# A change to a kernel

A Trainium2 kernel in Tile. Each change is traced through the code before it is run; then its result is given, and at the end why.

## The inputs

The reference program's inputs, by name, type and shape:

~~~text
x: float32 [4, 1024, 512]
ctx_1024: float32 [4, 1024, 512]
L0_xattn_Wq: float32 [512, 512]
L0_xattn_Wk: float32 [512, 512]
L0_xattn_Wv: float32 [512, 512]
L0_xattn_bv: float32 [512]
L0_xattn_Wo: float32 [512, 512]
L0_xattn_bo: float32 [512]
L0_ffn_controller: float32 [512, 32, 4]
L0_ffn_f1: float32 [512, 32, 4, 32]
L0_ffn_bias: float32 [32, 4, 32]
L0_ffn_f2: float32 [32, 4, 32, 512]
~~~

## The kernel

This version passes the check below.

~~~python
import math
from collections import deque
from contextlib import ExitStack
import concourse.bass as bass
import concourse.tile as tile
from concourse import mybir
from concourse.bass import ds, ts
from concourse.masks import make_identity
from concourse._compat import with_exitstack
F32 = mybir.dt.float32
BF16 = mybir.dt.bfloat16
AF = mybir.ActivationFunctionType
ALU = mybir.AluOpType
AX = mybir.AxisListType
PSUM = bass.MemoryType.PSUM
P = 128
EPS = 1e-5
NEG = -3.0e38
def layernorm_stats(nc, pool, x, n, eps_exp):
    stats = pool.tile([P, n, 6], F32, tag="ln_stats", name="ln_stats")
    mv = pool.tile([P, n, 2], F32, tag="ln_mv", name="ln_mv")
    rstd = pool.tile([P, n], F32, tag="ln_rstd", name="ln_rstd")
    for i in range(n):
        nc.vector.bn_stats(stats[:, i, :], x[:, i, :])
        nc.vector.bn_aggr(mv[:, i, :], stats[:, i, :])
    nc.vector.tensor_scalar_add(rstd, mv[:, :, 1], EPS)
    nc.gpsimd.tensor_tensor(rstd, rstd, eps_exp[:, :n], ALU.pow)
    return mv, rstd
@with_exitstack
def attention_phase(ctx: ExitStack, tc, consts, x, ctxT, wqT, wkT, wvT, bv, woT, bo, x2_dram):
    nc = tc.nc
    ident, ident16, mhalf = consts
    B, D, S = ctxT.shape
    H, HD = 16, 32
    NC = D // P
    NT = S // P
    HT = NT // 2
    HS = S // 2
    scale = 1.0 / math.sqrt(HD)
    wpool = ctx.enter_context(tc.tile_pool(name="attn_w", bufs=1))
    cpool = ctx.enter_context(tc.tile_pool(name="attn_ctx", bufs=2))
    kvpool = ctx.enter_context(tc.tile_pool(name="attn_kv", bufs=2))
    qpool = ctx.enter_context(tc.tile_pool(name="attn_q", bufs=2))
    ppool = ctx.enter_context(tc.tile_pool(name="attn_p", bufs=3))
    spool = ctx.enter_context(tc.tile_pool(name="attn_small", bufs=4))
    opool = ctx.enter_context(tc.tile_pool(name="attn_out", bufs=2))
    ps_s = ctx.enter_context(tc.tile_pool(name="ps_s", bufs=2, space=PSUM))
    ps_t = ctx.enter_context(tc.tile_pool(name="ps_t", bufs=2, space=PSUM))
    ps_av = ctx.enter_context(tc.tile_pool(name="ps_av", bufs=1, space=PSUM))
    ps_m = ctx.enter_context(tc.tile_pool(name="ps_m", bufs=1, space=PSUM))
    weights = {}
    def load_weight(key, src):
        w = wpool.tile([P, NC, D], F32, tag=f"w_{key}", name=f"w_{key}")
        nc.sync.dma_start(w, src.rearrange("(c p) n -> p c n", p=P))
        weights[key] = w
    x_t = x.rearrange("b (h t p) d -> b h p t d", p=P, t=HT)
    def load_x(b, half):
        xt = qpool.tile([P, HT, D], F32, tag="xt", name=f"xt_{b}_{half}")
        nc.sync.dma_start(xt, x_t[b, half])
        return xt
    def load_ctx(b, half):
        ct = cpool.tile([P, NC, HS], F32, tag="ct", name=f"ct_{b}_{half}")
        nc.sync.dma_start(ct, ctxT[b, :, ts(half, HS)].rearrange("(c p) t -> p c t", p=P))
        return ct
    xt0 = load_x(0, 0)
    load_weight("k", wkT)
    ct0 = load_ctx(0, 0)
    load_weight("v", wvT)
    load_weight("q", wqT)
    bv_sb = wpool.tile([P, D], F32, tag="bv", name="bv_sb")
    nc.sync.dma_start(bv_sb, bv.partition_broadcast(P))
    bo_sb = wpool.tile([P, D], F32, tag="bo", name="bo_sb")
    nc.sync.dma_start(bo_sb, bo.partition_broadcast(P))
    load_weight("o", woT)
    masks = []
    for name, base in (("first", 0), ("strict", -1)):
        m = wpool.tile([P, P], BF16, tag=f"mask_{name}", name=f"mask_{name}")
        nc.gpsimd.memset(m, 0.0)
        nc.gpsimd.affine_select(
            out=m, in_=m, compare_op=ALU.is_ge, fill=NEG, base=base,
            pattern=[[-(P + 2), P]], channel_multiplier=P + 1,
        )
        masks.append(m)
    kv = {}
    def kv_steps(b, first_ct=None):
        def begin():
            kT = kvpool.tile([P, NC, S], F32, tag="kT", name=f"kT_{b}")
            v = kvpool.tile([P, NT, D], F32, tag="v", name=f"v_{b}")
            cts = [first_ct if first_ct is not None else load_ctx(b, 0), load_ctx(b, 1)]
            kv[b] = (kT, v, cts)
        def k_step(half, hc):
            kT, _, cts = kv[b]
            pk = ps_m.tile([P, 512], F32, tag="pm", name=f"pk_{b}_{half}_{hc}")
            for c in range(NC):
                nc.tensor.matmul(
                    pk, lhsT=weights["k"][:, c, ts(hc, P)], rhs=cts[half][:, c, :],
                    start=(c == 0), stop=(c == NC - 1),
                )
            nc.vector.tensor_copy(kT[:, hc, ts(half, HS)], pk)
        def v_step(half, t):
            _, v, cts = kv[b]
            pv = ps_m.tile([P, 512], F32, tag="pm", name=f"pv_{b}_{half}_{t}")
            for c in range(NC):
                nc.tensor.matmul(
                    pv, lhsT=cts[half][:, c, ts(t, P)], rhs=weights["v"][:, c, :],
                    start=(c == 0), stop=(c == NC - 1),
                )
            nc.vector.tensor_tensor(v[:, half * HT + t, :], pv, bv_sb, ALU.add)
        steps = [begin]
        for half in range(2):
            steps += [lambda half=half, hc=hc: k_step(half, hc) for hc in range(NC)]
            steps += [lambda half=half, t=t: v_step(half, t) for t in range(HT)]
        return steps
    qs = {}
    def q_steps(b, half, xt=None):
        def begin():
            t = load_x(b, half) if xt is None else xt
            mv, rstd = layernorm_stats(nc, spool, t, HT, mhalf)
            xnT = qpool.tile([P, NC, HS], F32, tag="xnT", name=f"xnT_{b}_{half}", bufs=1)
            qT = qpool.tile([P, NC, HS], F32, tag="qT", name=f"qT_{b}_{half}")
            qs[b, half] = (t, mv, rstd, xnT, qT)
        def n_step(i):
            t, mv, rstd, xnT, _ = qs[b, half]
            xn = qpool.tile([P, D], F32, tag="xn", name=f"xn_{b}_{half}_{i}")
            nc.vector.tensor_scalar(
                xn, t[:, i, :], mv[:, i, 0:1], rstd[:, i : i + 1], ALU.subtract, ALU.mult
            )
            px = ps_m.tile([P, NC, P], F32, tag="pm", name=f"px_{b}_{half}_{i}")
            for c in range(NC):
                nc.tensor.transpose(px[:, c, :], xn[:, ts(c, P)], ident)
            nc.vector.tensor_copy(xnT[:, :, ts(i, P)], px)
        def q_step(hc):
            _, _, _, xnT, qT = qs[b, half]
            pq = ps_m.tile([P, 512], F32, tag="pm", name=f"pq_{b}_{half}_{hc}")
            for c in range(NC):
                nc.tensor.matmul(
                    pq, lhsT=weights["q"][:, c, ts(hc, P)], rhs=xnT[:, c, :],
                    start=(c == 0), stop=(c == NC - 1),
                )
            nc.scalar.activation(qT[:, hc, :], pq, AF.Copy, scale=scale)
        steps = [begin]
        steps += [lambda i=i: n_step(i) for i in range(HT)]
        steps += [lambda hc=hc: q_step(hc) for hc in range(NC)]
        return steps
    def softmax_rows(b, half, i, h):
        kT, qT = kv[b][0], qs[b, half][4]
        it = half * HT + i
        w = (it + 1) * P
        hc, r = h // 4, ds((h % 4) * HD, HD)
        tag = f"{b}_{it}_{h}"
        sc = ps_s.tile([P, S], F32, tag="sc", name=f"sc_{tag}")
        for c0 in range(0, w, 512):
            n = min(512, w - c0)
            last = c0 + n == w
            nc.tensor.matmul(
                sc[:, ds(c0, n)], lhsT=qT[r, hc, ts(i, P)], rhs=kT[r, hc, ds(c0, n)],
                start=True, stop=not last,
            )
        nc.tensor.matmul(
            sc[:, ds(it * P, P)], lhsT=ident16, rhs=masks[0 if it == 0 else 1],
            start=False, stop=True,
        )
        nm = spool.tile([P, 1], F32, tag="nm", name=f"nm_{tag}")
        nc.vector.tensor_reduce(nm, sc[:, :w], AX.X, ALU.max, negate=True)
        pr = ppool.tile([P, S], F32, tag="pr", name=f"pr_{tag}")
        rs = spool.tile([P, 1], F32, tag="rs", name=f"rs_{tag}")
        nc.scalar.activation(pr[:, :w], sc[:, :w], AF.Exp, bias=nm, scale=1.0, accum_out=rs)
        rr = spool.tile([P, 1], F32, tag="rr", name=f"rr_{tag}")
        nc.vector.reciprocal(rr, rs)
        nc.vector.tensor_scalar_mul(pr[:, :w], pr[:, :w], rr)
        return pr
    def weigh_values(b, half, i, h, pr, av):
        v = kv[b][1]
        it = half * HT + i
        r = ds((h % 4) * HD, HD)
        tag = f"{b}_{it}_{h}"
        pT = ppool.tile([P, NT, P], F32, tag="pT", name=f"pT_{tag}")
        for j0 in range(0, it + 1, 4):
            n = min(4, it + 1 - j0)
            pt = ps_t.tile([P, 4, P], F32, tag="pt", name=f"pt_{tag}_{j0}")
            for j in range(n):
                nc.tensor.transpose(pt[:, j, :], pr[:, ts(j0 + j, P)], ident)
            if h % 4 == 0:
                nc.vector.tensor_copy(pT[:, ds(j0, n), :], pt[:, :n, :])
            else:
                nc.scalar.copy(pT[:, ds(j0, n), :], pt[:, :n, :])
        for j in range(it + 1):
            nc.tensor.matmul(
                av[r, h // 4, :], lhsT=v[:, j, ts(h, HD)], rhs=pT[:, j, :],
                start=(j == 0), stop=(j == it),
            )
    def finish_rows(b, half, i, av):
        xt = qs[b, half][0]
        it = half * HT + i
        tag = f"{b}_{it}"
        atT = opool.tile([P, NC, P], F32, tag="atT", name=f"atT_{tag}")
        nc.scalar.copy(atT, av)
        po = ps_m.tile([P, 512], F32, tag="pm", name=f"po_{tag}")
        for c in range(NC):
            nc.tensor.matmul(
                po, lhsT=atT[:, c, :], rhs=weights["o"][:, c, :],
                start=(c == 0), stop=(c == NC - 1),
            )
        x2 = opool.tile([P, D], F32, tag="x2", name=f"x2_{tag}")
        nc.vector.tensor_tensor(x2, po, bo_sb, ALU.add)
        nc.gpsimd.tensor_tensor(x2, x2, xt[:, i, :], ALU.add)
        nc.gpsimd.dma_start(x2_dram[ds(b * S + it * P, P), :], x2)
    def prepare_steps(u):
        b, half = divmod(u, 2)
        steps = kv_steps(b) if half == 0 else []
        return steps + q_steps(b, half)
    for step in kv_steps(0, ct0) + q_steps(0, 0, xt0):
        step()
    behind = deque()
    for u in range(2 * B):
        b, half = divmod(u, 2)
        ahead = deque(prepare_steps(u + 1) if u + 1 < 2 * B else [])
        n_ahead, at_head = len(ahead), 0
        for i in range(HT):
            av = ps_av.tile([P, NC, P], F32, tag="av", name=f"av_{u}_{i}")
            for h in range(H):
                pr = softmax_rows(b, half, i, h)
                if len(behind) == 2:
                    behind.popleft()()
                def values(b=b, half=half, i=i, h=h, pr=pr, av=av):
                    weigh_values(b, half, i, h, pr, av)
                    if h == H - 1:
                        finish_rows(b, half, i, av)
                behind.append(values)
                at_head += 1
                while ahead and (n_ahead - len(ahead)) * HT * H < at_head * n_ahead:
                    ahead.popleft()()
    while behind:
        behind.popleft()()
@with_exitstack
def ffn_phase(ctx: ExitStack, tc, consts, x2_dram, ctrl, f1, biasT, f2, tie, out, y_dram):
    nc = tc.nc
    ident, _, mhalf = consts
    N, D = x2_dram.shape
    ES, F, T = 128, 32, 32
    G = N // T
    NT = N // P
    NC = D // P
    NQ = ES // 4
    GH = G // 2
    keep = ctx.enter_context(tc.tile_pool(name="ffn_keep", bufs=1))
    permT = keep.tile([ES, N], F32, tag="permT", name="permT")
    inner = keep.tile([P, NQ, G], F32, tag="inner", name="inner")
    bias_sb = keep.tile([P, NQ], F32, tag="bias", name="bias_sb")
    nc.sync.dma_start(bias_sb, biasT)
    with ExitStack() as first:
        rows = first.enter_context(tc.tile_pool(name="ffn_rows", bufs=1))
        xn = rows.tile([P, NT, D], F32, tag="xn2", name="xn2")
        perm = rows.tile([P, NT, ES], F32, tag="perm", name="perm")
        with ExitStack() as routing:
            rpool = routing.enter_context(tc.tile_pool(name="ffn_route", bufs=2))
            rw = routing.enter_context(tc.tile_pool(name="ffn_route_w", bufs=1))
            ps_x = routing.enter_context(tc.tile_pool(name="ps_x", bufs=3, space=PSUM))
            ps_l = routing.enter_context(tc.tile_pool(name="ps_l", bufs=2, space=PSUM))
            ctrl_sb = rw.tile([P, NC, ES], F32, tag="ctrl", name="ctrl_sb")
            nc.sync.dma_start(ctrl_sb, ctrl.rearrange("(c p) e -> p c e", p=P))
            tie_sb = rw.tile([P, T], F32, tag="tie", name="tie_sb")
            nc.sync.dma_start(tie_sb, tie)
            NB = 4
            for q in range(NT // NB):
                xt = rpool.tile([P, NB, D], F32, tag="xt", name=f"xt2_{q}")
                nc.sync.dma_start(
                    xt, x2_dram[ts(q, NB * P), :].rearrange("(t p) d -> p t d", p=P)
                )
                mv, rstd = layernorm_stats(nc, rpool, xt, NB, mhalf)
                xnT = rpool.tile([P, NC, NB * P], F32, tag="xnT", name=f"xnT2_{q}")
                for i in range(NB):
                    t = q * NB + i
                    nc.vector.tensor_scalar(
                        xn[:, t, :], xt[:, i, :], mv[:, i, 0:1], rstd[:, i : i + 1],
                        ALU.subtract, ALU.mult,
                    )
                    px = ps_x.tile([P, NC, P], F32, tag="px", name=f"px2_{t}")
                    for c in range(NC):
                        nc.tensor.transpose(px[:, c, :], xn[:, t, ts(c, P)], ident)
                    nc.scalar.copy(xnT[:, :, ts(i, P)], px)
                pl = ps_l.tile([ES, NB * P], F32, tag="pl", name=f"pl_{q}")
                for c in range(NC):
                    nc.tensor.matmul(
                        pl, lhsT=ctrl_sb[:, c, :], rhs=xnT[:, c, :],
                        start=(c == 0), stop=(c == NC - 1),
                    )
                ng = NB * P // T
                lg = rpool.tile([ES, ng, T], F32, tag="lg", name=f"lg_{q}")
                nc.vector.tensor_tensor(
                    lg, pl.rearrange("e (g t) -> e g t", t=T),
                    tie_sb.unsqueeze(1).to_broadcast([ES, ng, T]), ALU.add,
                )
                mx = rpool.tile([ES, ng], F32, tag="mx", name=f"mx_{q}")
                nc.vector.tensor_reduce(mx, lg, AX.X, ALU.max)
                nc.vector.tensor_tensor(
                    permT[:, ts(q, NB * P)].rearrange("e (g t) -> e g t", t=T), lg,
                    mx.unsqueeze(2).to_broadcast([ES, ng, T]), ALU.is_equal,
                )
                pp = ps_x.tile([P, NB, ES], F32, tag="px", name=f"pp_{q}")
                for i in range(NB):
                    nc.tensor.transpose(pp[:, i, :], permT[:, ts(q * NB + i, P)], ident)
                nc.scalar.copy(perm[:, ts(q, NB), :], pp)
        dpool = first.enter_context(tc.tile_pool(name="ffn_disp", bufs=2))
        f1pool = first.enter_context(tc.tile_pool(name="ffn_f1", bufs=4))
        ps_d = first.enter_context(tc.tile_pool(name="ps_d", bufs=4, space=PSUM))
        ps_i = first.enter_context(tc.tile_pool(name="ps_i", bufs=4, space=PSUM))
        TH = NT // 2
        QB = NQ // 4
        for half in range(2):
            pis = [
                ps_i.tile([P, QB, GH], F32, tag="pi", name=f"pi_{half}_{k}") for k in range(4)
            ]
            for c in range(NC):
                f1s = []
                for k in range(4):
                    f1k = f1pool.tile([P, QB * P], F32, tag="f1", name=f"f1_{half}_{c}_{k}")
                    nc.sync.dma_start(f1k, f1[ts(c, P), ts(k, QB * P)])
                    f1s.append(f1k)
                disp = dpool.tile([P, ES, GH], F32, tag="disp", name=f"disp_{half}_{c}")
                disp_v = disp.rearrange("p e (t r) -> p r t e", r=4)
                for tb in range(TH // 4):
                    pds = [
                        ps_d.tile([P, 4, ES], F32, tag="pd", name=f"pd_{half}_{c}_{tb}_{r}")
                        for r in range(4)
                    ]
                    for i in range(4):
                        t = half * TH + tb * 4 + i
                        for r in range(4):
                            nc.tensor.matmul(
                                pds[r][:, i, :],
                                lhsT=xn[ts(r, T), t, ts(c, P)],
                                rhs=perm[ts(r, T), t, :],
                                start=True, stop=True,
                            )
                    for r in range(4):
                        dst = disp_v[:, r, ts(tb, 4), :]
                        if r % 2 == 0:
                            nc.vector.tensor_copy(dst, pds[r])
                        else:
                            nc.scalar.copy(dst, pds[r])
                for k in range(4):
                    for q in range(QB):
                        for j in range(4):
                            es = (k * QB + q) * 4 + j
                            nc.tensor.matmul(
                                pis[k][ts(j, F), q, :],
                                lhsT=f1s[k][:, ds((q * 4 + j) * F, F)],
                                rhs=disp[:, es, :],
                                start=(c == 0 and q == 0), stop=(c == NC - 1),
                                skip_group_check=True,
                            )
            for k in range(4):
                for q in range(QB):
                    nq = k * QB + q
                    nc.scalar.activation(
                        inner[:, nq, ts(half, GH)], pis[k][:, q, :], AF.Relu,
                        bias=bias_sb[:, nq : nq + 1],
                    )
    with ExitStack() as second:
        f2pool = second.enter_context(tc.tile_pool(name="ffn_f2", bufs=2))
        ypool = second.enter_context(tc.tile_pool(name="ffn_y", bufs=3))
        gpool = second.enter_context(tc.tile_pool(name="ffn_g", bufs=4))
        xpool = second.enter_context(tc.tile_pool(name="ffn_x", bufs=3))
        ps_y = second.enter_context(tc.tile_pool(name="ps_y", bufs=6, space=PSUM))
        ps_o = second.enter_context(tc.tile_pool(name="ps_o", bufs=2, space=PSUM))
        for qb in range(NQ // 8):
            f2b = f2pool.tile([P, 8, D], F32, tag="f2", name=f"f2_{qb}")
            nc.sync.dma_start(f2b, f2[ts(qb, 8 * P), :].rearrange("(q p) d -> p q d", p=P))
            for qi in range(8):
                q = qb * 8 + qi
                y = ypool.tile([G, 4, D], F32, tag="y", name=f"y_{q}")
                for j in range(4):
                    py = ps_y.tile([G, D], F32, tag="py", name=f"py_{q}_{j}")
                    nc.tensor.matmul(
                        py, lhsT=inner[ts(j, F), q, :], rhs=f2b[ts(j, F), qi, :],
                        start=True, stop=True,
                    )
                    if j % 2 == 0:
                        nc.vector.tensor_copy(y[:, j, :], py)
                    else:
                        nc.scalar.copy(y[:, j, :], py)
                nc.gpsimd.dma_start(y_dram[:, ts(q, 4), :], y)
        for t in range(NT):
            yg = gpool.tile([ES, 4, D], F32, tag="yg", name=f"yg_{t}")
            nc.sync.dma_start(yg, y_dram[ts(t, 4), :, :].rearrange("g e d -> e g d"))
            xt = xpool.tile([P, D], F32, tag="xr", name=f"xr_{t}")
            nc.sync.dma_start(xt, x2_dram[ts(t, P), :])
            po = ps_o.tile([P, D], F32, tag="po", name=f"po2_{t}")
            for r in range(4):
                nc.tensor.matmul(
                    po[ts(r, T), :], lhsT=permT[:, ds(t * P + r * T, T)], rhs=yg[:, r, :],
                    start=True, stop=True,
                )
            ot = xpool.tile([P, D], F32, tag="ot", name=f"ot_{t}")
            nc.vector.tensor_tensor(ot, po, xt, ALU.add)
            nc.gpsimd.dma_start(out[ts(t, P), :], ot)
@with_exitstack
def xattn_ffn(ctx: ExitStack, tc, x, ctxT, wqT, wkT, wvT, bv, woT, bo, ctrl, f1, biasT, f2, tie, out):
    nc = tc.nc
    B, S, D = x.shape
    N = B * S
    cpool = ctx.enter_context(tc.tile_pool(name="consts", bufs=1))
    dram = ctx.enter_context(tc.tile_pool(name="scratch", bufs=1, space=bass.MemoryType.DRAM))
    ident = cpool.tile([P, P], F32, tag="ident", name="ident")
    make_identity(nc, ident)
    ident16 = cpool.tile([P, P], BF16, tag="ident16", name="ident16")
    nc.vector.tensor_copy(ident16, ident)
    mhalf = cpool.tile([P, 4], F32, tag="mhalf", name="mhalf")
    nc.gpsimd.memset(mhalf, -0.5)
    consts = (ident, ident16, mhalf)
    x2_dram = dram.tile([N, D], F32, tag="x2d", name="x2_dram")
    y_dram = dram.tile([N // 32, 128, D], F32, tag="yd", name="y_dram")
    attention_phase(tc, consts, x, ctxT, wqT, wkT, wvT, bv, woT, bo, x2_dram)
    ffn_phase(tc, consts, x2_dram, ctrl, f1, biasT, f2, tie, out, y_dram)
def kernel(**inputs):
    import numpy as np
    import concourse.bacc as bacc
    from concourse.bass_utils import run_bass_kernel_spmd
    a = {k.replace("L0_", ""): np.asarray(v) for k, v in inputs.items()}
    B, S, D = a["x"].shape
    tie = np.arange(32, dtype=np.float32) * (np.float32(1e-6) / np.float32(31))
    arrays = {
        "x": a["x"],
        "ctxT": a["ctx_1024"].transpose(0, 2, 1),
        "wqT": a["xattn_Wq"].T,
        "wkT": a["xattn_Wk"].T,
        "wvT": a["xattn_Wv"].T,
        "bv": a["xattn_bv"],
        "woT": a["xattn_Wo"].T,
        "bo": a["xattn_bo"],
        "ctrl": a["ffn_controller"].reshape(D, 128),
        "f1": a["ffn_f1"].reshape(D, 4096),
        "biasT": a["ffn_bias"].reshape(32, 128).T,
        "f2": a["ffn_f2"].reshape(4096, D),
        "tie": np.broadcast_to(tie, (128, 32)),
    }
    arrays = {f"in_{k}_dram": np.ascontiguousarray(v) for k, v in arrays.items()}
    nc = bacc.Bacc("TRN2", target_bir_lowering=False, num_devices=1)
    args = [
        nc.dram_tensor(k, v.shape, mybir.dt.from_np(v.dtype), kind="ExternalInput").ap()
        for k, v in arrays.items()
    ]
    out = nc.dram_tensor("out_dram", (B * S, D), F32, kind="ExternalOutput").ap()
    with tile.TileContext(nc) as tc:
        xattn_ffn(tc, *args, out)
    r = run_bass_kernel_spmd(nc, [arrays], core_ids=[0])
    return r.results[0]["out_dram"].reshape(B, S, D)
~~~

## The check

Each version is built for the chip and then run in the instruction-level simulator with its race detector on. The run must end, and the outputs must be finite and agree with the reference within bounds. A version can fail by a data race, a semaphore race, a deadlock, NaN or inf, wrong values, a read of memory that it has not written, or a refusal by the build. The simulator fills memory that was never written with NaN and refuses most reads of bytes that still belong to an earlier tile. Tile gives a tile its slot at its first write; tiles of one tag take their slots in the order in which the code first writes them, while other ready work may be reordered; a deadlock over slots is found when the kernel is built.

## Change 1, to the kernel above

~~~diff
--- before.py
+++ after.py
@@ -31,21 +31,22 @@
     nc = tc.nc
     ident, ident16, mhalf = consts
     B, D, S = ctxT.shape
-    H, HD = 16, 32
+    HD = 32
     NC = D // P
     NT = S // P
-    HT = NT // 2
-    HS = S // 2
+    R = P // HD
+    HS = 512
     scale = 1.0 / math.sqrt(HD)
+    NU = B * NC
     wpool = ctx.enter_context(tc.tile_pool(name="attn_w", bufs=1))
-    cpool = ctx.enter_context(tc.tile_pool(name="attn_ctx", bufs=2))
-    kvpool = ctx.enter_context(tc.tile_pool(name="attn_kv", bufs=2))
+    cpool = ctx.enter_context(tc.tile_pool(name="attn_ctx", bufs=3))
+    kvpool = ctx.enter_context(tc.tile_pool(name="attn_kv", bufs=3))
     qpool = ctx.enter_context(tc.tile_pool(name="attn_q", bufs=2))
-    ppool = ctx.enter_context(tc.tile_pool(name="attn_p", bufs=3))
-    spool = ctx.enter_context(tc.tile_pool(name="attn_small", bufs=4))
+    ppool = ctx.enter_context(tc.tile_pool(name="attn_p", bufs=7))
+    apool = ctx.enter_context(tc.tile_pool(name="attn_acc", bufs=3))
+    spool = ctx.enter_context(tc.tile_pool(name="attn_small", bufs=2))
     opool = ctx.enter_context(tc.tile_pool(name="attn_out", bufs=2))
-    ps_s = ctx.enter_context(tc.tile_pool(name="ps_s", bufs=2, space=PSUM))
-    ps_t = ctx.enter_context(tc.tile_pool(name="ps_t", bufs=2, space=PSUM))
+    ps_s = ctx.enter_context(tc.tile_pool(name="ps_s", bufs=3, space=PSUM))
     ps_av = ctx.enter_context(tc.tile_pool(name="ps_av", bufs=1, space=PSUM))
     ps_m = ctx.enter_context(tc.tile_pool(name="ps_m", bufs=1, space=PSUM))
     weights = {}
@@ -53,25 +54,96 @@
         w = wpool.tile([P, NC, D], F32, tag=f"w_{key}", name=f"w_{key}")
         nc.sync.dma_start(w, src.rearrange("(c p) n -> p c n", p=P))
         weights[key] = w
-    x_t = x.rearrange("b (h t p) d -> b h p t d", p=P, t=HT)
-    def load_x(b, half):
-        xt = qpool.tile([P, HT, D], F32, tag="xt", name=f"xt_{b}_{half}")
-        nc.sync.dma_start(xt, x_t[b, half])
-        return xt
+    cts, xnTs = {}, {}
     def load_ctx(b, half):
         ct = cpool.tile([P, NC, HS], F32, tag="ct", name=f"ct_{b}_{half}")
         nc.sync.dma_start(ct, ctxT[b, :, ts(half, HS)].rearrange("(c p) t -> p c t", p=P))
-        return ct
-    xt0 = load_x(0, 0)
-    load_weight("k", wkT)
-    ct0 = load_ctx(0, 0)
-    load_weight("v", wvT)
-    load_weight("q", wqT)
-    bv_sb = wpool.tile([P, D], F32, tag="bv", name="bv_sb")
-    nc.sync.dma_start(bv_sb, bv.partition_broadcast(P))
-    bo_sb = wpool.tile([P, D], F32, tag="bo", name="bo_sb")
-    nc.sync.dma_start(bo_sb, bo.partition_broadcast(P))
-    load_weight("o", woT)
+        cts[b, half] = ct
+    x_t = x.rearrange("b (h t p) d -> b h p t d", p=P, t=4)
+    def ln_steps(b):
+        held = {}
+        def begin(half):
+            if half == 0:
+                xnTs[b] = qpool.tile([P, NC, S], F32, tag="xnT", name=f"xnT_{b}", bufs=1)
+            xt = qpool.tile([P, 4, D], F32, tag="xt", name=f"xt_{b}_{half}", bufs=1)
+            nc.sync.dma_start(xt, x_t[b, half])
+            held[half] = (xt, *layernorm_stats(nc, spool, xt, 4, mhalf))
+        def step(t):
+            half, i = divmod(t, 4)
+            if i == 0:
+                begin(half)
+            xt, mv, rstd = held[half]
+            xn = qpool.tile([P, D], F32, tag="xn", name=f"xn_{b}_{t}")
+            nc.vector.tensor_scalar(
+                xn, xt[:, i, :], mv[:, i, 0:1], rstd[:, i : i + 1], ALU.subtract, ALU.mult
+            )
+            px = ps_m.tile([P, NC, P], F32, tag="pm", name=f"px_{b}_{t}")
+            for c in range(NC):
+                nc.tensor.transpose(px[:, c, :], xn[:, ts(c, P)], ident)
+            nc.scalar.copy(xnTs[b][:, :, ts(t, P)], px)
+        return [lambda t=t: step(t) for t in range(NT)]
+    ks, vs, qs = {}, {}, {}
+    def kq_steps(u):
+        b, hc = divmod(u, NC)
+        def k_step(half):
+            if half == 0:
+                ks[u] = kvpool.tile([P, S], F32, tag="kT", name=f"kT_{u}")
+            pk = ps_m.tile([P, HS], F32, tag="pm", name=f"pk_{u}_{half}")
+            for c in range(NC):
+                nc.tensor.matmul(
+                    pk, lhsT=weights["k"][:, c, ts(hc, P)], rhs=cts[b, half][:, c, :],
+                    start=(c == 0), stop=(c == NC - 1),
+                )
+                yield
+            nc.scalar.copy(ks[u][:, ts(half, HS)], pk)
+        def q_step(half):
+            if half == 0:
+                qs[u] = kvpool.tile([P, S], F32, tag="qT", name=f"qT_{u}")
+            pq = ps_m.tile([P, HS], F32, tag="pm", name=f"pq_{u}_{half}")
+            for c in range(NC):
+                nc.tensor.matmul(
+                    pq, lhsT=weights["q"][:, c, ts(hc, P)], rhs=xnTs[b][:, c, ts(half, HS)],
+                    start=(c == 0), stop=(c == NC - 1),
+                )
+                yield
+            nc.scalar.activation(qs[u][:, ts(half, HS)], pq, AF.Copy, scale=scale)
+        return [q_step(0), k_step(0), q_step(1), k_step(1)]
+    def v_steps(u):
+        b, hc = divmod(u, NC)
+        def v_step(half):
+            if half == 0:
+                vs[u] = kvpool.tile([P, NT, P], F32, tag="v", name=f"v_{u}", bufs=2)
+            pv = ps_m.tile([P, 4, P], F32, tag="pm", name=f"pv_{u}_{half}")
+            for t in range(4):
+                for c in range(NC):
+                    nc.tensor.matmul(
+                        pv[:, t, :], lhsT=cts[b, half][:, c, ts(t, P)],
+                        rhs=weights["v"][:, c, ts(hc, P)],
+                        start=(c == 0), stop=(c == NC - 1),
+                    )
+                yield
+            nc.vector.tensor_tensor(
+                vs[u][:, ts(half, 4), :], pv,
+                bv_sb[:, ts(hc, P)].unsqueeze(1).to_broadcast([P, 4, P]), ALU.add,
+            )
+        return [v_step(0), v_step(1)]
+    atTs = {}
+    def o_steps(b):
+        def o_step(t):
+            xt = opool.tile([P, D], F32, tag="xr", name=f"xr_{b}_{t}")
+            nc.sync.dma_start(xt, x[b, ts(t, P), :])
+            nc.gpsimd.tensor_tensor(xt, xt, bo_sb, ALU.add)
+            po = ps_m.tile([P, D], F32, tag="pm", name=f"po_{b}_{t}")
+            for c in range(NC):
+                nc.tensor.matmul(
+                    po, lhsT=atTs[b * NC + c][:, ts(t, P)], rhs=weights["o"][:, c, :],
+                    start=(c == 0), stop=(c == NC - 1),
+                )
+                yield
+            x2 = opool.tile([P, D], F32, tag="x2", name=f"x2_{b}_{t}")
+            nc.vector.tensor_tensor(x2, po, xt, ALU.add)
+            nc.gpsimd.dma_start(x2_dram[ds(b * S + t * P, P), :], x2)
+        return [o_step(t) for t in range(NT)]
     masks = []
     for name, base in (("first", 0), ("strict", -1)):
         m = wpool.tile([P, P], BF16, tag=f"mask_{name}", name=f"mask_{name}")
@@ -81,157 +153,241 @@
             pattern=[[-(P + 2), P]], channel_multiplier=P + 1,
         )
         masks.append(m)
-    kv = {}
-    def kv_steps(b, first_ct=None):
-        def begin():
-            kT = kvpool.tile([P, NC, S], F32, tag="kT", name=f"kT_{b}")
-            v = kvpool.tile([P, NT, D], F32, tag="v", name=f"v_{b}")
-            cts = [first_ct if first_ct is not None else load_ctx(b, 0), load_ctx(b, 1)]
-            kv[b] = (kT, v, cts)
-        def k_step(half, hc):
-            kT, _, cts = kv[b]
-            pk = ps_m.tile([P, 512], F32, tag="pm", name=f"pk_{b}_{half}_{hc}")
-            for c in range(NC):
+    ones16 = wpool.tile([P, P], BF16, tag="ones16", name="ones16")
+    nc.gpsimd.memset(ones16, 1.0)
+    pick = wpool.tile([P, 4, HD], F32, tag="pick", name="pick")
+    spread = wpool.tile([P, 4, P], F32, tag="spread", name="spread")
+    nc.gpsimd.memset(pick, 0.0)
+    for g in range(4):
+        for m in range(g, HD, 4):
+            nc.gpsimd.memset(pick[:, g, m : m + 1], 1.0)
+        nc.vector.tensor_copy(
+            spread[:, g, :].rearrange("p (r m) -> p r m", m=HD),
+            ident.rearrange("p (r m) -> p r m", m=HD)[:, :, g : g + 1].to_broadcast([P, R, HD]),
+        )
+    mxs_tiles = []
+    for n in range(2):
+        m = wpool.tile([P, 4, R, HD], BF16, tag=f"mxs{n}", name=f"mxs{n}")
+        nc.vector.memset(m, 0.0)
+        mxs_tiles.append(m)
+    nms, mxTs = {}, {}
+    pieces = [(i, c0, min(HS, (i + 1) * P - c0)) for i in range(NT) for c0 in range(0, (i + 1) * P, HS)]
+    def score_piece(u, k):
+        i, c0, n = pieces[k]
+        kT, qT = ks[u], qs[u]
+        half = i // 4
+        if (u, half) not in nms:
+            nms[u, half] = spool.tile([P, 2, 4, R], F32, tag=f"nm{half}", name=f"nm_{u}_{half}")
+        nm = nms[u, half]
+        scs = [
+            ps_s.tile([P, 2, HS], F32, tag="sc", name=f"sc_{u}_{k}_{g}") for g in range(2)
+        ]
+        diag = c0 + n == (i + 1) * P
+        for r in range(R):
+            rr = ds(r * HD, HD)
+            nc.tensor.matmul(
+                scs[r // 2][:, r % 2, :n], lhsT=qT[rr, ts(i, P)], rhs=kT[rr, ds(c0, n)],
+                start=True, stop=not diag,
+            )
+        if diag:
+            for r in range(R):
                 nc.tensor.matmul(
-                    pk, lhsT=weights["k"][:, c, ts(hc, P)], rhs=cts[half][:, c, :],
-                    start=(c == 0), stop=(c == NC - 1),
-                )
-            nc.vector.tensor_copy(kT[:, hc, ts(half, HS)], pk)
-        def v_step(half, t):
-            _, v, cts = kv[b]
-            pv = ps_m.tile([P, 512], F32, tag="pm", name=f"pv_{b}_{half}_{t}")
-            for c in range(NC):
+                    scs[r // 2][:, r % 2, ds(n - P, P)], lhsT=ident16,
+                    rhs=masks[0 if i == 0 else 1], start=False, stop=True,
+                )
+        for g in range(2):
+            nc.vector.tensor_reduce(
+                nm[:, c0 // HS, i % 4, ts(g, 2)], scs[g][:, :, :n], AX.X, ALU.max, negate=True
+            )
+    def split_maxima(u, half):
+        nm = nms.pop((u, half))
+        if half == 1:
+            nc.vector.tensor_tensor(nm[:, 0], nm[:, 0], nm[:, 1], ALU.min)
+        mxs = mxs_tiles[half]
+        n = nm[:, 0]
+        nc.vector.tensor_copy(mxs[:, :, :, 0], n)
+        rest = spool.tile([P, 4, R], F32, tag="rest", name=f"rest_{u}_{half}")
+        nc.vector.tensor_tensor(rest, n, mxs[:, :, :, 0], ALU.subtract)
+        nc.vector.tensor_copy(mxs[:, :, :, 1], rest)
+        nc.vector.tensor_tensor(rest, rest, mxs[:, :, :, 1], ALU.subtract)
+        nc.vector.tensor_copy(mxs[:, :, :, 2], rest)
+        pt = ps_m.tile([P, 4, P], BF16, tag="pm", name=f"pmx_{u}_{half}")
+        for i in range(4):
+            nc.tensor.transpose(pt[:, i, :], mxs[:, i].rearrange("p r m -> p (r m)"), ident16)
+        mxT = spool.tile([P, HS], BF16, tag=f"mxT{half}", name=f"mxT_{u}_{half}")
+        nc.vector.tensor_copy(mxT, pt.rearrange("p i q -> p (i q)"))
+        mxTs[u, half] = mxT
+    blocks = [(h, j) for h in range(2) for j in range(4 * (h + 1))]
+    prs, accs, avs = {}, {}, {}
+    def first_query(h, j):
+        return max(0, j - 4 * h) * P
+    def key_block(u, k):
+        h, j = blocks[k]
+        kT, qT, mxT = ks[u], qs[u], mxTs[u, h]
+        q0 = first_query(h, j)
+        n = HS - q0
+        scs = [
+            ps_s.tile([P, 2, HS], F32, tag="sc", name=f"st_{u}_{k}_{g}") for g in range(2)
+        ]
+        for r in range(R):
+            rr = ds(r * HD, HD)
+            nc.tensor.matmul(
+                scs[r // 2][:, r % 2, :n], lhsT=kT[rr, ts(j, P)],
+                rhs=qT[rr, ds(h * HS + q0, n)], start=True, stop=False,
+            )
+        for r in range(R):
+            rr = ds(r * HD, HD)
+            nc.tensor.matmul(
+                scs[r // 2][:, r % 2, :n], lhsT=ones16[rr, :], rhs=mxT[rr, ds(q0, n)],
+                start=False, stop=True,
+            )
+        prs[u, k] = []
+        for g in range(2):
+            pr = ppool.tile([P, 2, HS], F32, tag="pr", name=f"pr_{u}_{k}_{g}")
+            nc.scalar.activation(pr[:, :, :n], scs[g][:, :, :n], AF.Exp)
+            if j >= 4 * h:
+                d = pr[:, :, :P]
+                nc.gpsimd.affine_select(
+                    out=d, in_=d, compare_op=ALU.is_ge, fill=0.0, base=0 if j == 0 else -1,
+                    pattern=[[0, 2], [P + 1, P]], channel_multiplier=-(P + 2),
+                )
+            prs[u, k].append(pr)
+        for g, engine in ((0, nc.vector), (1, nc.gpsimd)):
+            pr = prs[u, k][g]
+            if j == 1:
+                acc = apool.tile([P, 2, HS], F32, tag="acc", name=f"acc_{u}_{h}_{g}")
+                accs[u, h, g] = acc
+                before = prs[u, k - 1][g]
+                if q0:
+                    engine.tensor_copy(acc[:, :, :q0], before[:, :, :q0])
+                engine.tensor_tensor(acc[:, :, q0:], before[:, :, q0:], pr[:, :, :n], ALU.add)
+            elif j > 1:
+                acc = accs[u, h, g][:, :, q0:]
+                engine.tensor_tensor(acc, acc, pr[:, :, :n], ALU.add)
+    def weigh_values(u, k):
+        h, j = blocks[k]
+        q0 = first_query(h, j)
+        last = 4 * (h + 1) - 1
+        if j == 0:
+            avs[u, h] = ps_av.tile([P, HS], F32, tag="av", name=f"av_{u}_{h}")
+        pr = prs[u, k]
+        for r in range(R):
+            rr = ds(r * HD, HD)
+            nc.tensor.matmul(
+                avs[u, h][rr, q0:], lhsT=vs[u][:, j, rr], rhs=pr[r // 2][:, r % 2, : HS - q0],
+                start=(j == 0), stop=(j == last),
+            )
+        if j == last:
+            raw = opool.tile([P, HS], F32, tag="raw", name=f"raw_{u}_{h}")
+            nc.scalar.copy(raw, avs.pop((u, h)))
+            avs[u, h] = raw
+        if k:
+            prs.pop((u, k - 1), None)
+    def normalize(u, h):
+        pd = ps_m.tile([P, P], F32, tag="pm", name=f"pd_{u}_{h}")
+        for g in range(4):
+            for r in range(R):
                 nc.tensor.matmul(
-                    pv, lhsT=cts[half][:, c, ts(t, P)], rhs=weights["v"][:, c, :],
-                    start=(c == 0), stop=(c == NC - 1),
-                )
-            nc.vector.tensor_tensor(v[:, half * HT + t, :], pv, bv_sb, ALU.add)
-        steps = [begin]
-        for half in range(2):
-            steps += [lambda half=half, hc=hc: k_step(half, hc) for hc in range(NC)]
-            steps += [lambda half=half, t=t: v_step(half, t) for t in range(HT)]
-        return steps
-    qs = {}
-    def q_steps(b, half, xt=None):
-        def begin():
-            t = load_x(b, half) if xt is None else xt
-            mv, rstd = layernorm_stats(nc, spool, t, HT, mhalf)
-            xnT = qpool.tile([P, NC, HS], F32, tag="xnT", name=f"xnT_{b}_{half}", bufs=1)
-            qT = qpool.tile([P, NC, HS], F32, tag="qT", name=f"qT_{b}_{half}")
-            qs[b, half] = (t, mv, rstd, xnT, qT)
-        def n_step(i):
-            t, mv, rstd, xnT, _ = qs[b, half]
-            xn = qpool.tile([P, D], F32, tag="xn", name=f"xn_{b}_{half}_{i}")
-            nc.vector.tensor_scalar(
-                xn, t[:, i, :], mv[:, i, 0:1], rstd[:, i : i + 1], ALU.subtract, ALU.mult
-            )
-            px = ps_m.tile([P, NC, P], F32, tag="pm", name=f"px_{b}_{half}_{i}")
-            for c in range(NC):
-                nc.tensor.transpose(px[:, c, :], xn[:, ts(c, P)], ident)
-            nc.vector.tensor_copy(xnT[:, :, ts(i, P)], px)
-        def q_step(hc):
-            _, _, _, xnT, qT = qs[b, half]
-            pq = ps_m.tile([P, 512], F32, tag="pm", name=f"pq_{b}_{half}_{hc}")
-            for c in range(NC):
-                nc.tensor.matmul(
-                    pq, lhsT=weights["q"][:, c, ts(hc, P)], rhs=xnT[:, c, :],
-                    start=(c == 0), stop=(c == NC - 1),
-                )
-            nc.scalar.activation(qT[:, hc, :], pq, AF.Copy, scale=scale)
-        steps = [begin]
-        steps += [lambda i=i: n_step(i) for i in range(HT)]
-        steps += [lambda hc=hc: q_step(hc) for hc in range(NC)]
-        return steps
-    def softmax_rows(b, half, i, h):
-        kT, qT = kv[b][0], qs[b, half][4]
-        it = half * HT + i
-        w = (it + 1) * P
-        hc, r = h // 4, ds((h % 4) * HD, HD)
-        tag = f"{b}_{it}_{h}"
-        sc = ps_s.tile([P, S], F32, tag="sc", name=f"sc_{tag}")
-        for c0 in range(0, w, 512):
-            n = min(512, w - c0)
-            last = c0 + n == w
-            nc.tensor.matmul(
-                sc[:, ds(c0, n)], lhsT=qT[r, hc, ts(i, P)], rhs=kT[r, hc, ds(c0, n)],
-                start=True, stop=not last,
-            )
-        nc.tensor.matmul(
-            sc[:, ds(it * P, P)], lhsT=ident16, rhs=masks[0 if it == 0 else 1],
-            start=False, stop=True,
+                    pd[ds(r * HD, HD), :], lhsT=pick[:, g, :],
+                    rhs=accs[u, h, r // 2][:, r % 2, ts(g, P)],
+                    start=(g == 0), stop=(g == 3),
+                )
+        rd = spool.tile([P, P], F32, tag="rd", name=f"rd_{u}_{h}")
+        nc.vector.reciprocal(rd, pd)
+        yield True
+        pb = ps_m.tile([P, 4, P], F32, tag="pm", name=f"pb_{u}_{h}")
+        for g in range(4):
+            nc.tensor.matmul(pb[:, g, :], lhsT=spread[:, g, :], rhs=rd, start=True, stop=True)
+        if h == 0:
+            atTs[u] = opool.tile([P, S], F32, tag="atT", name=f"atT_{u}", bufs=5)
+        nc.vector.tensor_tensor(
+            atTs[u][:, ts(h, HS)], avs.pop((u, h)), pb.rearrange("p g q -> p (g q)"), ALU.mult
         )
-        nm = spool.tile([P, 1], F32, tag="nm", name=f"nm_{tag}")
-        nc.vector.tensor_reduce(nm, sc[:, :w], AX.X, ALU.max, negate=True)
-        pr = ppool.tile([P, S], F32, tag="pr", name=f"pr_{tag}")
-        rs = spool.tile([P, 1], F32, tag="rs", name=f"rs_{tag}")
-        nc.scalar.activation(pr[:, :w], sc[:, :w], AF.Exp, bias=nm, scale=1.0, accum_out=rs)
-        rr = spool.tile([P, 1], F32, tag="rr", name=f"rr_{tag}")
-        nc.vector.reciprocal(rr, rs)
-        nc.vector.tensor_scalar_mul(pr[:, :w], pr[:, :w], rr)
-        return pr
-    def weigh_values(b, half, i, h, pr, av):
-        v = kv[b][1]
-        it = half * HT + i
-        r = ds((h % 4) * HD, HD)
-        tag = f"{b}_{it}_{h}"
-        pT = ppool.tile([P, NT, P], F32, tag="pT", name=f"pT_{tag}")
-        for j0 in range(0, it + 1, 4):
-            n = min(4, it + 1 - j0)
-            pt = ps_t.tile([P, 4, P], F32, tag="pt", name=f"pt_{tag}_{j0}")
-            for j in range(n):
-                nc.tensor.transpose(pt[:, j, :], pr[:, ts(j0 + j, P)], ident)
-            if h % 4 == 0:
-                nc.vector.tensor_copy(pT[:, ds(j0, n), :], pt[:, :n, :])
+    fill, due = deque(), deque()
+    def run(steps):
+        for step in steps:
+            if callable(step):
+                step()
             else:
-                nc.scalar.copy(pT[:, ds(j0, n), :], pt[:, :n, :])
-        for j in range(it + 1):
-            nc.tensor.matmul(
-                av[r, h // 4, :], lhsT=v[:, j, ts(h, HD)], rhs=pT[:, j, :],
-                start=(j == 0), stop=(j == it),
-            )
-    def finish_rows(b, half, i, av):
-        xt = qs[b, half][0]
-        it = half * HT + i
-        tag = f"{b}_{it}"
-        atT = opool.tile([P, NC, P], F32, tag="atT", name=f"atT_{tag}")
-        nc.scalar.copy(atT, av)
-        po = ps_m.tile([P, 512], F32, tag="pm", name=f"po_{tag}")
-        for c in range(NC):
-            nc.tensor.matmul(
-                po, lhsT=atT[:, c, :], rhs=weights["o"][:, c, :],
-                start=(c == 0), stop=(c == NC - 1),
-            )
-        x2 = opool.tile([P, D], F32, tag="x2", name=f"x2_{tag}")
-        nc.vector.tensor_tensor(x2, po, bo_sb, ALU.add)
-        nc.gpsimd.tensor_tensor(x2, x2, xt[:, i, :], ALU.add)
-        nc.gpsimd.dma_start(x2_dram[ds(b * S + it * P, P), :], x2)
-    def prepare_steps(u):
-        b, half = divmod(u, 2)
-        steps = kv_steps(b) if half == 0 else []
-        return steps + q_steps(b, half)
-    for step in kv_steps(0, ct0) + q_steps(0, 0, xt0):
-        step()
-    behind = deque()
-    for u in range(2 * B):
-        b, half = divmod(u, 2)
-        ahead = deque(prepare_steps(u + 1) if u + 1 < 2 * B else [])
-        n_ahead, at_head = len(ahead), 0
-        for i in range(HT):
-            av = ps_av.tile([P, NC, P], F32, tag="av", name=f"av_{u}_{i}")
-            for h in range(H):
-                pr = softmax_rows(b, half, i, h)
-                if len(behind) == 2:
-                    behind.popleft()()
-                def values(b=b, half=half, i=i, h=h, pr=pr, av=av):
-                    weigh_values(b, half, i, h, pr, av)
-                    if h == H - 1:
-                        finish_rows(b, half, i, av)
-                behind.append(values)
-                at_head += 1
-                while ahead and (n_ahead - len(ahead)) * HT * H < at_head * n_ahead:
-                    ahead.popleft()()
-    while behind:
-        behind.popleft()()
+                for _ in step:
+                    pass
+    def some(count):
+        if due and next(due[0], None) is None:
+            due.popleft()
+        while count > 0 and fill:
+            step = fill[0]
+            if callable(step):
+                fill.popleft()()
+                count -= 1
+            else:
+                try:
+                    next(step)
+                    count -= 1
+                except StopIteration:
+                    fill.popleft()
+    load_weight("q", wqT)
+    ln0 = ln_steps(0)
+    run(ln0[:1])
+    load_ctx(0, 0)
+    load_weight("k", wkT)
+    load_ctx(0, 1)
+    load_weight("v", wvT)
+    bv_sb = wpool.tile([P, D], F32, tag="bv", name="bv_sb")
+    nc.sync.dma_start(bv_sb, bv.partition_broadcast(P))
+    bo_sb = wpool.tile([P, D], F32, tag="bo", name="bo_sb")
+    nc.sync.dma_start(bo_sb, bo.partition_broadcast(P))
+    load_weight("o", woT)
+    run(ln0[1:])
+    run(kq_steps(0))
+    STEPS = len(blocks)
+    LAG = 2
+    pending = deque()
+    for u in range(-1, NU):
+        b, hc = divmod(u, NC)
+        todo = []
+        if u >= 0:
+            if hc == 0 and b > 0:
+                todo += o_steps(b - 1)
+        if u + 1 < NU:
+            todo += v_steps(u + 1)
+        if u + 2 < NU:
+            todo += kq_steps(u + 2)
+        if hc == 1 and b + 1 < B and u >= 0:
+            todo += ln_steps(b + 1)
+            load_ctx(b + 1, 0)
+        if hc == 2 and b + 1 < B and u >= 0:
+            load_ctx(b + 1, 1)
+        fill.extend(todo)
+        weight = sum(1 if callable(t) else 4 for t in todo)
+        given = 0
+        for k in range(STEPS):
+            if u + 1 < NU:
+                score_piece(u + 1, k)
+                if k == 4:
+                    split_maxima(u + 1, 0)
+            share = weight * (k + 1) // STEPS - given
+            some(share)
+            given += share
+            if u >= 0:
+                if k == 1 and (u, 1) not in mxTs:
+                    split_maxima(u, 1)
+                key_block(u, k)
+            if len(pending) > LAG - 1:
+                pending.popleft()()
+            if u >= 0:
+                def after(u=u, k=k):
+                    weigh_values(u, k)
+                    h, j = blocks[k]
+                    if j == 4 * (h + 1) - 1:
+                        due.append(normalize(u, h))
+                pending.append(after)
+        run(fill)
+        fill.clear()
+    while pending:
+        pending.popleft()()
+    while due:
+        some(0)
+    run(o_steps(B - 1))
 @with_exitstack
 def ffn_phase(ctx: ExitStack, tc, consts, x2_dram, ctrl, f1, biasT, f2, tie, out, y_dram):
     nc = tc.nc
~~~

### Trace

1. The diff by hunk.
- Hunk 1: `R=4`, `HS=512`, `NU=B*NC`; ct and kv pools at 3 slots, pr 7, acc 3, small 2; `ps_s` 3 slots; `ps_t` removed.
- Hunk 2: `ln_steps`, and generators `kq_steps`, `v_steps`, `o_steps`, all on PSUM tag `pm` (1 slot); `xnT` and `xt` 1 slot, `v` 2.
- Hunk 3: constants `ones16`, `pick`, `spread`, `mxs`; `score_piece`, `split_maxima`, `key_block`, `weigh_values`, `normalize`; tags `sc`, `nm`, `mxT`, `pr`, `acc`, `av`, `raw`, `rd`, `atT` (5); a new driver loop.

2. Sizes. `pi` is `[P, 8, GH]` in one bank, which suggests GH=64, N=4096, B=4. With D=512 and S=1024: NC=4, NT=8, NU=16. `pieces` has 4+8=12 entries, as does `blocks`.

3. Space. PSUM: `sc` 3×2 banks, `av` 1, `pm` 1, total 8. SBUF bytes per partition:
- wpool 32768+4096+512+256+512+2048+2048=42240
- ct 24576; kv 12288+12288+8192=32768; qpool 16384+8192+4096=28672
- pr 28672; acc 12288; spool 192+64+64+512+128+4096+1024=6080
- opool 3×4096+20480=32768; consts 800

The total is 208864. The Trainium skill, "SBUF — State Buffer", gives about 208 KiB usable, so about 4,000 bytes remain.

4. Maxima. `nm[:, c0 // HS, i % 4, ts(g, 2)]` for half 0 gets only index 0 (k=0..3), and `split_maxima(u+1, 0)` at k=4 reads only `nm[:, 0]`. Half 1 gets both indices at k=4..11 and is split at k=1 of the next u. Piece (4,512,128) has row 0 fully masked, giving about +3e38. That is finite, and `ALU.min` discards it. `mxs` columns 3..31 are zero from the memset. The transpose puts (r,m) on partitions, so `ones16[rr, :]` sums three bf16 parts into −max per query column.

5. PSUM groups. Each head r owns the bank `scs[r // 2][:, r % 2]`. In `key_block` both matmuls into a bank use the same row tile `rr`. In `score_piece` the second write is a full 128-row matmul, issued after the 32-row one. The Trainium skill, "PSUM — Partial Sum Buffer", states that matmuls start and complete in program order, that its row-tile collision concerns tiles of one tiling mode, and that a first matmul clears bits only on the quadrants it writes. So the four `start` matmuls into `av[rr]` and `pd[r*32:]` are independent. `pv` groups run one after another, and `pb` never accumulates. `pt` is bf16 from a bf16 transpose with even, aligned runs.

6. Mask and sums. The new select keeps `base + 129q − 130p ≥ 0`, the transpose of `base + 129p − 130c`. It applies to the first P columns when `j >= 4*h`, the diagonal block since `q0=(j−4h)P`. Can Exp overflow on future keys before they are zeroed? That needs a score 88 above the row maximum, which scores scaled by 1/√32 are unlikely to reach. At h=0, j=1 (q0=128), `before` has 512 written columns; the copy covers :128 and the add covers 128:. At h=1, j=1, q0=0 and the add writes everything. `prs[u, k-1]` is popped by `weigh_values(u,k)`, two trips later.

7. Normalisation. `pick[:, g, m]=1` for m%4=g gives `pd[32r+m, q]` = the column sum of query block m%4. `spread[p, g, (r m)] = ident[p, 32r+g]` gives `pb[(r m), g, q] = rd[32r+g, q]`, matching `raw` column g·128+q. Every sum contains the term near exp(0), so the reciprocal is finite. GpSimd operands (`pr`, `acc`, `xr`, `bo_sb`) are all SBUF, and each VectorE op has at most one PSUM input.

8. Names before use. `divmod(-1,4)=(−1,3)` triggers no loads. `xnTs[1]` is made at u=1 and read by `kq_steps(4)` at u=2. `cts[1,1]` is loaded at the top of u=2, before `k_step(1)` runs. `weigh_values(u,k)` runs at trip k+2, so `normalize(u,0)` runs at k=6 and 7, and `normalize(u,1)` at k=2 and 3 of u+1. At u=4 the weight is 56, with cumulative shares 4, 9, 14, 18, 23. `o_step(4)` reads `atTs[3]` half 1 at count 20 (k=4), after the write at k=3.

9. Slots whose freeing comes later in the code.
- `v`: at u=1 the weight is 32, with shares 2 and 3, so `v_2` is written at k=1 before `weigh_values(0,11)` frees `v_0`. That call needs only `pr_0_11` and the live `av`, so it is ready work that can be moved ahead.
- `acc`: the fourth tile (k=5) waits for `pd` at k=6. `pd` reads only h=0 accumulators and waits for earlier `pm` tiles, none of which reads `acc` or `pr`. The same holds at k=1 against k=2.
- `ct_1_1` waits for `v_step(0)` of unit 3, which needs no sync DMA behind it.
- `xnT_1` follows `kq_steps(3)` in `todo`.
- `pr` has 6 live of 7; `kT` and `qT` hold u..u+2; `atT_5` (u=5) follows `o_steps(0)` (u=4); `raw` is freed two trips after its write.

No cycle forms among these.

10. `pm` held across a `yield`. `pt`, `pd` or `pb` may be allocated while `pk`, `pq`, `pv` or `po` is half accumulated. The newcomer waits for the slot, so the open group's bits stay intact. The holder's remaining matmuls must not depend on the newcomer. The tight case is u=4, k=3. At count 14 `po_0_3` has two matmuls done, and `pb` waits for it. The multiply after `pb` writes `atTs[3][:, 512:1024]`, and the later matmul c=3 reads `atTs[3][:, 384:512]`. The ranges `ts(h, HS)` and `ts(t, P)` are disjoint, so the printed lines carry no data dependence. The Trainium skill does not say how finely such accesses are tracked.

11. Tail. After u=15, `pending` runs blocks 10 and 11, `some(0)` twice finishes `normalize(15,1)`, and `o_steps(3)` follows. `x2 = po + (x + bo)` writes rows `b*S + t*P` for all 32 tiles. The removed blocks held no explicit semaphores.

12. Weighing. No fault certain on every schedule was found. Space fits narrowly, indices and masks agree, and every read has a prior write. The riskiest new access is the `po` read of `atTs[3]` while `pb` waits on the single `pm` slot. It is closed by `atTs[u][:, ts(h, HS)]` being disjoint from `ts(t, P)` for t=3. A build deadlock there, or a space refusal, is the remaining risk. The version is expected to pass.

Verdict before the run: it passes the check (chance of passing: 72 in 100).

### Result

The version passed the check.

## Why change 1 passed

A near version failed with a data race:

~~~text
PsumBankConflict: PSUM bank conflict (core 0): PE WRITE(sc_0_0_0_297) and the earlier PE WRITE(sc_0_0_0_297) both use PSUM bank 0, partitions 0-31, and nothing orders them: the earlier instruction is PE instruction #54 and engine PE is only synchronized with PE instructions through #44. PSUM collision: two Tensor Engine matmuls from different row tiles (stationary operands at SBUF partitions 0 and 32, tiling mode 32x128) write the same PSUM bank quadrant (partitions 0-127 and 0-127) without ordering. The PE array runs different row tiles of one tiling mode concurrently; on trn2 this is NRT error 1004 (PSUM_COLLISION) at 4 or more fp32 columns per matmul and silently wrong sums at 1-2 columns [cut]
~~~

From that version to this one:

~~~diff
--- before.py
+++ after.py
@@ -191,12 +191,9 @@
             )
         if diag:
-            for s in range(R):
-                for r in range(R):
-                    rr = ds(((r + s) % R) * HD, HD)
-                    nc.tensor.matmul(
-                        scs[r // 2][:, r % 2, ds(n - P, P)], lhsT=ident16[rr, :],
-                        rhs=masks[0 if i == 0 else 1][rr, :],
-                        start=False, stop=(s == R - 1),
-                    )
+            for r in range(R):
+                nc.tensor.matmul(
+                    scs[r // 2][:, r % 2, ds(n - P, P)], lhsT=ident16,
+                    rhs=masks[0 if i == 0 else 1], start=False, stop=True,
+                )
         for g in range(2):
             nc.vector.tensor_reduce(
@@ -363,5 +360,5 @@
         fill.extend(todo)
         weight = sum(1 if callable(t) else 4 for t in todo)
-        done, given = 0, 0
+        given = 0
         for k in range(STEPS):
             if u + 1 < NU:
@@ -369,7 +366,5 @@
                 if k == 4:
                     split_maxima(u + 1, 0)
-            if len(pending) > LAG - 1:
-                pending.popleft()()
-            share = weight * (2 * k + 1) // (2 * STEPS) - given
+            share = weight * (k + 1) // STEPS - given
             some(share)
             given += share
@@ -378,4 +373,7 @@
                     split_maxima(u, 1)
                 key_block(u, k)
+            if len(pending) > LAG - 1:
+                pending.popleft()()
+            if u >= 0:
                 def after(u=u, k=k):
                     weigh_values(u, k)
@@ -384,7 +382,4 @@
                         due.append(normalize(u, h))
                 pending.append(after)
-            share = weight * (2 * k + 2) // (2 * STEPS) - given
-            some(share)
-            given += share
         run(fill)
         fill.clear()
~~~

The version holds because no PSUM bank gets writes from two different 32-row tiles while one PSUM tile holds it. The rule comes from the Trainium skill, "PSUM — Partial Sum Buffer": two TensorE writes from different row tiles of one tiling mode into one bank and quadrant collide, and software must order them. The near version's message states the same rule.

The tightest place is the causal mask add in `score_piece`. Each head owns one bank, `scs[r // 2][:, r % 2]`, and its score matmul uses the row tile `rr`. The mask is then added by one full 128-row matmul, `lhsT=ident16, rhs=masks[0 if i == 0 else 1]`, so no second 32-row tile touches that bank.

The near version split this add into 32-row pieces with `rr = ds(((r + s) % R) * HD, HD)`. For r=0 the bank got row tile 0 at s=0 and row tile 32 at s=1. The message matches: `sc_0_0_0_297`, bank 0, stationary operands at partitions 0 and 32, tiling mode 32x128. The later write is likely the s=1 piece, and the earlier one the s=0 piece or the score matmul.

`key_block` stays clear because both of its matmuls into a bank use the same `rr`. The 32-row write followed by a 128-row write into one bank in `score_piece` passed in the simulator; the check does not run it on a chip.

The trace in hindsight. The forecast was right. Step 5 decided it: one bank per head, the same `rr` in `key_block`, and a full 128-row mask matmul in `score_piece`. Step 12 named a different access as the riskiest.

Step 9 is false in "earlier `pm` tiles, none of which reads `acc` or `pr`": the matmuls into earlier `pd` tiles read `accs`, though only those of a previous half, so no cycle follows.

Step 2 inferred B=4 from the `pi` shape. Step 6 guessed the score range. The run settles step 3's space margin (208864 bytes, recounted) and step 10's doubt: no deadlock on `pm` arose.

To carry over. When a change packs heads into 32-row matmul tiles, list for each PSUM bank the start partitions of every stationary operand that writes it. Two different row tiles of one tiling mode in one bank and quadrant collide unless something orders them.
